# A change to a kernel

A Trainium2 kernel in raw Bass. Each change is traced through the code before it is run; then its result is given, and at the end why.

## The inputs

From the reference program:

~~~python
kernel_name = 'mk_conv_attn_hybrid_d2_conv_nchw512_r2_e72106'
~~~

The reference program's inputs, by name, type and shape:

~~~text
x: float32 [4, 256, 32, 32]
L0_conv_wq: float32 [32, 256]
L0_conv_bq: float32 [32]
L0_conv_wk: float32 [32, 256]
L0_conv_bk: float32 [32]
L0_conv_wv: float32 [256, 256]
L0_conv_bv: float32 [256]
L0_conv_gamma: float32 [1]
L1_attn_W1: float32 [256, 256]
L1_attn_W2: float32 [256, 256]
L1_attn_bias: float32 [256]
L1_ffn_expert_sel: float32 [32, 256]
L1_ffn_keys: float32 [32, 256, 64]
L1_ffn_values: float32 [32, 64, 256]
~~~

## The kernel

This version passes the check below. Parts that the changes do not touch are left out, as marked.

~~~python
import concourse.bass as bass
from concourse import mybir
from contextlib import ExitStack
F32 = mybir.dt.float32
F32R = mybir.dt.float32r
BF16 = mybir.dt.bfloat16
I32 = mybir.dt.int32
U32 = mybir.dt.uint32
ALU = mybir.AluOpType
ACT = mybir.ActivationFunctionType
AX = mybir.AxisListType
P = 128
B, C, H, W = 4, 256, 32, 32
HW = H * W
N = B * HW
TB = HW // P
NT = N // P
CH = C // P
QK = C // 8
WT = P // H
KB = W // WT
REACH = 32
NE, HID = 32, 64
CAP = N + P
ROW = C + 4
ID, WEIGHT, MEAN = C, C + 1, C + 2
HALF = P // 2
QUARTER = P // 4
SLOT_TILES = -(-(2 * N + NE * (QUARTER - 1)) // P)
MIN_FULL = (2 * N - NE * (P - 1)) // P
GROUP = 4
NB = 4
XB = 8
EARLY = 3
BY_ACT = 8
AHEAD = 5
FIRST_BY_SP = 2
SUMS = 4
SUM_ROWS = 8
TAIL_ROWS = 6
IN_PLACE = N - TAIL_ROWS * P
BLK = 8
LN_EPS = 1e-5
PB = NE * (HALF // BLK) // P
PR = NE * BLK // P
FILL_WARM = 6
DRAIN_WARM = 3
PLAN_WARM = 8
FIRST_WARM = 9
WARM = 14
PADROW = 2 * N
S_AV, S_TURN, S_MIX, S_NORM2, S_ROUTE, S_POS, S_SEND = 1, 2, 3, 4, 5, 6, 7
LAST = S_SEND
RB = 5
END_COPY = 6
LAST_FULL = 4
Q_STEP, K_STEP = 2, 3
def attention_moe(nc, x_cm, x_tok, wqk4, bqk4, wvT, bv, gamma, w1, w2, bias, selT, keys, values, out):
    slots_d = nc.dram_tensor("slot_rows", [NE * CAP + P, ROW], F32, kind="Internal").ap()
    with ExitStack() as ctx:
        def sb(name, shape, dt=F32):
            return ctx.enter_context(nc.sbuf_tensor(name, shape, dt))
        def ps(name, shape, dt=F32):
            return ctx.enter_context(nc.psum_tensor(name, shape, dt))
        def sem(name):
            return ctx.enter_context(nc.semaphore(name))
        wqk = sb("wqk", [P, CH, 5 * QK])
        bqk = sb("bqk", [4 * QK, 2])
        wv = sb("wv", [P, CH, C])
        gbv = sb("gbv", [P, C])
        gam = sb("gam", [P, 1])
        w12_hi = sb("w12_hi", [P, CH, 2, C], F32R)
        w12_lo = sb("w12_lo", [P, CH, 2, C], F32R)
        biasb = sb("biasb", [P, C])
        sels = sb("sels", [P, CH, NE])
        keys_s = sb("keys_s", [P, CH, NE, HID])
        values_s = sb("values_s", [P, NE, C])
        ident = sb("ident", [P, P])
        band = sb("band", [P, 2 * P])
        band_r = sb("band_r", [P, 2 * P], F32R)
        upper = sb("upper", [P, P], BF16)
        ones_b = sb("ones_b", [P, P], BF16)
        ones_f = sb("ones_f", [P, 4 * NE])
        warm = sb("warm", [P, 512], BF16)
        unused = sb("unused", [P, 1])
        iota_e = sb("iota_e", [P, 2, NE])
        lbase = sb("lbase", [P, 4, NE])
        ebase = lbase[:, 0, :]
        entry = sb("entry", [P, 2])
        twice = sb("twice", [P, 1])
        out_ids = sb("out_ids", [P, NT, 2])
        pad_rows = sb("pad_rows", [P, BLK, ROW])
        half_neg = sb("half_neg", [P, 1])
        xc_or_xin = sb("xc_or_xin", [P, max(2 * CH * HW, NB * GROUP * ROW)])
        xc = xc_or_xin[:, 0:2 * CH * HW].rearrange("p (b a n) -> p b a n", b=2, a=CH)
        q_s = sb("q_s", [P, 2, TB, H])
        k_s = sb("k_s", [P, 2, WT, KB, W])
        k_once = sb("k_once", [P, KB * W])
        vT = sb("vT", [P, 2, KB, C])
        xt = sb("xt", [P, 4, C])
        prob = sb("prob", [P, 2, KB * WT, W])
        gmax = sb("gmax", [P, 2, WT * KB])
        gsum = sb("gsum", [P, 2, WT * KB])
        ginv = sb("ginv", [P, 2, WT * KB])
        t1 = sb("t1", [P, 3, C])
        t1b = sb("t1b", [P, 3, C])
        squares = sb("squares", [P, C])
        eps_col = sb("eps_col", [P, 1])
        mv1 = sb("mv1", [P, 2, 2])
        rstd1 = sb("rstd1", [P, 2, 3])
        u1 = sb("u1", [P, 2, C])
        uT_hi = sb("uT_hi", [P, 2, CH, P], F32R)
        uT_lo = sb("uT_lo", [P, 2, CH, P], F32R)
        z_hi = sb("z_hi", [P, 3, C], F32R)
        z_lo = sb("z_lo", [P, 3, C], F32R)
        z_end = sb("z_end", [P, 2, C], F32R)
        band_end = sb("band_end", [P, P], F32R)
        t2 = sb("t2", [P, NT, C])
        w12 = t2[:, NT - 2 * CH:].rearrange("p (s a) n -> p s a n", s=2)
        w12_as = t2[:, NT - 2 * CH:].rearrange("p (s a) n -> p a s n", s=2)
        mv2 = sb("mv2", [P, 2, 2])
        rstd2 = sb("rstd2", [P, 2, 3])
        rows = sb("rows", [P, RB, 2, ROW])
        u2T = sb("u2T", [P, 2, CH, P])
        ex = sb("ex", [P, 2, NE])
        ex1 = sb("ex1", [P, 2, NE])
        sig = sb("sig", [P, 2, NE])
        top = sb("top", [P, 4, 8])
        topi = sb("topi", [P, 2, 8], U32)
        hot = sb("hot", [P, 2, 2, NE])
        hotb = sb("hotb", [P, 2, NE], BF16)
        seen = sb("seen", [P, NE], BF16)
        spot = sb("spot", [P, 2, NE])
        picked = sb("picked", [P, 2, 2, NE])
        slot = sb("slot", [P, RB, 2], I32)
        full_i = sb("full_i", [P, NE], I32)
        lists = sb("lists", [P, 4, NE])
        rest = sb("rest", [P, NE])
        over_half = sb("over_half", [P, NE])
        twice_rest = sb("twice_rest", [P, NE])
        quarters_i = sb("quarters_i", [P, NE], I32)
        tiles_i = sb("tiles_i", [P, NE], I32)
        plan_f = t1b.rearrange("p b n -> p (b n)")
        drow = plan_f[:, 0:4 * NE]
        plan_x = xt.rearrange("p b n -> p (b n)")
        tincl, texcl = (plan_x[:, (24 + 4 * i) * NE:(28 + 4 * i) * NE] for i in range(2))
# ... lines 147 to 174 left out
        QV = far - (-(XB - NB) * GROUP * ROW // C)
        xin_far = t2[:, far:].rearrange("p t n -> p (t n)")[:, 0:(XB - NB) * GROUP * ROW].rearrange(
            "p (b k r) -> p b k r", b=XB - NB, k=GROUP)
        dest = sb("dest", [P, 2 * NB, GROUP], I32)
# ... lines 179 to 184 left out
        vv = rows.rearrange("p t r n -> p (t r n)")[:, 0:4 * GROUP * C // 2].rearrange(
            "p (b k r n) -> p b k r n", b=2, k=GROUP // 2, r=2)
        hT_half = t2[:, 0:2 * GROUP * P // C].rearrange("p t n -> p (t n)").rearrange("p (b k n) -> p b k n", b=2, k=GROUP)
        vv_half = vv.rearrange("p b k r n -> p (b k r) n").rearrange("p (b k) n -> p b k n", k=GROUP)
        pads_as_keys = pad_rows.rearrange("p k r -> p (k r)")[:, 0:2 * GROUP * C].rearrange("p (t k a n) -> p t k a n", t=2, k=GROUP, a=CH)
        tail = xc_or_xin[:, 0:2 * TAIL_ROWS * C].rearrange("p (r n) -> p r n", r=2)
        yb = vT[:, :, :, :].rearrange("p a (b k) n -> p (a b) k n", k=GROUP)
        X = ps("X", [P, 2048])
        bank = [X[:, i * 512:(i + 1) * 512] for i in range(4)] + [ps(f"bank{i}", [P, 512])[:, :] for i in range(4, 8)]
        E = X.rearrange("p (w c) -> p w c", w=WT)[:, :, 0:KB * W]
        hz_p = bank[4]
        t2_p = bank[5][:, 0:C].rearrange("p (a n) -> p a n", a=CH)
        lg_p = bank[5][:, C + NE:C + 2 * NE]
        uT_p = bank[6][:, 0:C].rearrange("p (a n) -> p a n", a=CH)
        qk_p = bank[6][:, C:2 * C]
        av_p = bank[7][:, 0:C]
        v_p = bank[7][:, C:2 * C]
        first_k_p, first_q_p = [bank[4], bank[5]], bank[6][:, 0:TB * H]
        first_v_p = [bank[i][:, C:2 * C] for i in (7, 4, 5, 6)]
        BEFORE_E, BEFORE_SUM, BEFORE_E1 = 1, 3, 4
        cnt_p = bank[4][:, 0:NE]
        sched_p = bank[7][0:4, 0:P]
        T_p = [bank[q].rearrange("p (k a n) -> p k a n", k=2, a=CH) for q in range(2)]
        H_two = [bank[2 + b].rearrange("p (w k n) -> p w k n", w=GROUP // 2, k=2) for b in range(2)]
        H_half = [bank[2 + b].rearrange("p (k n) -> p k n", k=GROUP) for b in range(2)]
        Y_p = [[bank[i + side].rearrange("p (k n) -> p k n", k=GROUP // 2) for side in range(2)] for i in (6, 4)]
        ld_wqk, ld_bqk, ld_first = sem("ld_wqk"), sem("ld_bqk"), [sem(f"ld_first{c}") for c in range(2)]
        ld_wv, ld_wmix, ld_bcast, ld_keys = sem("ld_wv"), sem("ld_wmix"), sem("ld_bcast"), sem("ld_keys")
        ld_xc = [sem(f"ld_xc{i}") for i in range(2)]
        ld_xt = [sem(f"ld_xt{i}") for i in range(4)]
        pick_step, next_step, spare_done, warm_ready = sem("pick_step"), sem("next_step"), sem("spare_done"), sem("warm_ready")
        const_raw, const_done, gbv_done = sem("const_raw"), sem("const_done"), sem("gbv_done")
        k_spread = sem("k_spread")
        q_mm, k_mm, q_out, k_out, v_mm, v_out = sem("q_mm"), sem("k_mm"), sem("q_out"), sem("k_out"), sem("v_mm"), sem("v_out")
        e_mm, max_done, centred, exp_done = sem("e_mm"), sem("max_done"), sem("centred"), sem("exp_done")
        sum_done, inv_done, prob_done, av_mm = sem("sum_done"), sem("inv_done"), sem("prob_done"), sem("av_mm")
        t1_done, mv1_done, ve1_done = sem("t1_done"), sem("mv1_done"), sem("ve1_done")
        rstd1_done, u1_done, t1b_done = sem("rstd1_done"), sem("u1_done"), sem("t1b_done")
        w_hi_done, w_lo_done, uT_hi_done = sem("w_hi_done"), sem("w_lo_done"), sem("uT_hi_done")
        uT_mm, uT_lo_done, hz_mm, h_mm, t2_done = sem("uT_mm"), sem("uT_lo_done"), sem("hz_mm"), sem("h_mm"), sem("t2_done")
        band_done, z_hi_done, z_lo_done = sem("band_done"), sem("z_hi_done"), sem("z_lo_done")
        z_ended, end_clear = [sem(f"z_ended{i}") for i in range(2)], sem("end_clear")
        mv2_done, ve2_done, rstd2_done = sem("mv2_done"), sem("ve2_done"), sem("rstd2_done")
        u2_done, u2_copied, u2T_mm, u2T_out = sem("u2_done"), sem("u2_copied"), sem("u2T_mm"), sem("u2T_out")
        lg_mm, ex_done, ex1_done, sig_done = sem("lg_mm"), sem("ex_done"), sem("ex1_done"), sem("sig_done")
        top_done, topi_done, hot_done = sem("top_done"), sem("topi_done"), sem("hot_done")
        hotb_done, pos_mm, seen_done, spot_done = sem("hotb_done"), sem("pos_mm"), sem("seen_done"), sem("spot_done")
        picked_done, slot_done, cols_done = sem("picked_done"), sem("slot_done"), sem("cols_done")
        scattered = [sem(f"scattered{i}") for i in range(RB)]
        cnt_mm, plan, padr_done = sem("cnt_mm"), sem("plan"), sem("padr_done")
        sched_done, sched_mm, sched_out = sem("sched_done"), sem("sched_mm"), sem("sched_out")
        ld_rows = [sem(f"ld_rows{i}") for i in range(XB)]
        nmr1_done, nmr2_done, pads_done = sem("nmr1_done"), sem("nmr2_done"), sem("pads_done")
        mean_done, rebuilt = sem("mean_done"), sem("rebuilt")
        zeroed = sem("zeroed")
        cols_out, T_mm, T_out, H_mm, hid_out = sem("cols_out"), sem("T_mm"), sem("T_out"), sem("H_mm"), sem("hid_out")
# ... lines 241 to 244 left out
        def after(eng, s, n):
            if n > 0:
                eng.wait_ge(s, n)
        def loaded(eng, regs, words, largest):
            eng.reg_load(regs, words)
            return [eng.snap(r, min_val=0, max_val=largest) for r in regs]
        GROUPS = SLOT_TILES // GROUP
        NO_PAD_GROUPS = MIN_FULL // GROUP
        WHOLE_GROUPS = (2 * N - NE * (P - QUARTER)) // P // GROUP
        QUARTER_GROUPS = GROUPS - NE * QUARTER // P // GROUP
        def parts(n):
            return 1 if n < WHOLE_GROUPS else 2 if n < QUARTER_GROUPS else 4
        def rows_loaded(n):
            return 16 * GROUP * sum(parts(m) for m in range(n % XB, n + 1, XB))
        def row_buffer(n):
            return xin[:, n % XB] if n % XB < NB else xin_far[:, n % XB - NB]
        def tail_rows(r):
            return out[r * N + IN_PLACE:(r + 1) * N, :].rearrange("(p k) e -> p (k e)", k=TAIL_ROWS)
        def tail_half(i):
            return slice(i * TAIL_ROWS * C // 2, (i + 1) * TAIL_ROWS * C // 2)
        def sent_before(n):
            return 16 * GROUP * (n // NB)
        def all_sent(i):
            return 16 * GROUP * len(range(i, GROUPS, NB))
        def side_of(k):
            return slice((k % 2) * HID, (k % 2 + 1) * HID)
        def entries(what, n):
            if parts(n) == 4:
                at = (n - QUARTER_GROUPS) * 4 * GROUP
                return sched_i[2 * what + 1:2 * what + 2, at:at + 4 * GROUP]
            at = n * 2 * GROUP
            return sched_i[2 * what:2 * what + 1, at:at + 2 * GROUP]
        def entry_of(n, k, r):
            return k * max(parts(n), 2) + r
        def keys_at(n, k, r):
            if parts(n) == 1:
                return kk_two[:, n % 2, k // 2, :, side_of(k)]
            if parts(n) == 2:
                return kk_half[:, n % 2, k, :, side_of(r)]
            return quarter_keys(n, k, r // 2)[:, :, side_of(r)]
        def quarter_keys(n, k, two):
            return pads_as_keys[:, two, k] if n == QUARTER_GROUPS else kk_half[:, two, k]
        def quarter_values(n, k, two):
            return t2[:, QV + two * GROUP + k, :] if n == QUARTER_GROUPS else vv_half[:, two, k, :]
        def proj_work(s):
            b, j = s // TB + 1, s % TB
            return (b, j) if s >= 0 and b < B else None
        def end_copied(t):
            return 0 <= t < NT - LAST_FULL and t % TB < TB - 1
        def ends_copied(t):
            return len([n for n in range(t % 2, t + 1, 2) if end_copied(n)])
        def k_made(b):
            return 2 + b
        def tile(s, lag):
            return s - lag if 0 <= s - lag < NT else None
        def tiles(s, lag):
            if lag not in (S_MIX, S_NORM2, S_ROUTE):
                return [s - lag] if 0 <= s - lag < NT else []
            if s - lag == NT - 2:
                return [NT - 2, NT - 1]
            return [s - lag] if 0 <= s - lag < NT - 2 else []
        def hz_at(t):
            return bank[1 + t % 2] if t >= NT - 2 else hz_p
        def u2T_at(t):
            return bank[3][:, 0:C].rearrange("p (a n) -> p a n", a=CH) if t == NT - 1 else t2_p
        def pos_at():
            return bank[0][:, C:C + NE]
        def h_at(t):
            return hz_at(t)[:, 0:C]
        def z_at(t):
            return hz_at(t)[:, C:2 * C]
        def xc_loads(b):
            return 16 * (b // 2 + b % 2)
        def v_no(b, j):
            return b * KB + j
        def v_at(b, j):
            return bank[4][:, C:2 * C] if (b, j) == (1, 0) else v_p
        block = ctx.enter_context(nc.Block())
        @block.sync
        def _(sp):
            half = "(a p) n -> p a n"
            sp.dma_start(wqk[:, :, :], wqk4.rearrange(half, p=P)).then_inc(ld_wqk, 16)
            for c in range(2):
                sp.dma_start(xc[:, 0, :, c * HW // 2:(c + 1) * HW // 2],
                             x_cm[:, c * HW // 2:(c + 1) * HW // 2].rearrange(half, p=P)).then_inc(ld_first[c], 16)
            sp.dma_start(bqk[:, :], bqk4).then_inc(ld_bqk, 16)
            sp.dma_start(wv[:, :, :], wvT.rearrange(half, p=P)).then_inc(ld_wv, 16)
            sp.dma_start(gbv[:, :], bv.to_broadcast([P, C])).then_inc(ld_bcast, 16)
            sp.dma_start(gam[:, :], gamma.to_broadcast([P, 1])).then_inc(ld_bcast, 16)
            sp.dma_start(biasb[:, :], bias.to_broadcast([P, C])).then_inc(ld_bcast, 16)
            sp.dma_start(xc[:, 1, :, :], x_cm[:, HW:2 * HW].rearrange(half, p=P)).then_inc(ld_xc[1], 16)
            sp.dma_start(w12[:, 0], w1.rearrange(half, p=P)).then_inc(ld_wmix, 16)
            sp.dma_start(w12[:, 1], w2.rearrange(half, p=P)).then_inc(ld_wmix, 16)
            sp.dma_start(sels[:, :, :], selT.rearrange(half, p=P)).then_inc(ld_wmix, 16)
            def spread_k(b):
                sp.wait_ge(k_out, k_made(b))
                after(sp, e_mm, TB * (b - 1))
                for c in range(WT):
                    for g in range(WT):
                        sp.dma_start(k_s[c * QK:(c + 1) * QK, b % 2, g].rearrange("p j v -> p (j v)"),
                                     k_once[g * QK:(g + 1) * QK, :]).then_inc(k_spread, 16)
            def copy_end(t):
                sp.wait_ge(z_lo_done, t + 1)
                after(sp, h_mm, t)
                for part, z in enumerate((z_hi, z_lo)):
                    sp.dma_start(z_end[part * REACH:(part + 1) * REACH, t % 2, :].bitcast(F32),
                                 z[P - REACH:P, t % 3, :].bitcast(F32)).then_inc(z_ended[t % 2], 16)
            for t in range(NT):
                if t == 4:
                    sp.dma_start(keys_s[:, :, :, :], keys.rearrange("(a p) e h -> p a e h", p=P)).then_inc(ld_keys, 16)
                    for side in range(2):
                        sp.dma_start(values_s[side * HID:(side + 1) * HID, :, :], values).then_inc(ld_keys, 16)
                if t >= 4:
                    sp.wait_ge(t1_done, t - 3)
                sp.dma_start(xt[:, t % 4, :], x_tok[t * P:(t + 1) * P, :]).then_inc(ld_xt[t % 4], 16)
                if end_copied(t - END_COPY):
                    copy_end(t - END_COPY)
                if t % TB == TB - 1 and t // TB + 1 < B:
                    spread_k(t // TB + 1)
                b = t // TB + 2
                if t % TB == 4 and 2 <= b < B:
                    sp.wait_ge(v_mm, v_no(b - 2, KB - 1) + 1)
                    sp.wait_ge(q_mm, b - 1)
                    sp.wait_ge(k_mm, k_made(b - 2))
                    sp.dma_start(xc[:, b % 2, :, :],
                                 x_cm[:, b * HW:(b + 1) * HW].rearrange(half, p=P)).then_inc(ld_xc[b % 2], 16)
            for t in range(NT - END_COPY, NT):
                if end_copied(t):
                    copy_end(t)
            sp.wait_ge(const_done, 1)
            sp.dma_start(slots_d[NE * CAP:NE * CAP + P, :], pad_rows[:, 0, :]).then_inc(spare_done, 16)
            sp.wait_ge(spare_done, 16)
            sp.wait_ge(sched_out, 1)
            starts = [sp.alloc_register(f"start{k}") for k in range(4 * (GROUP - 1))]
            def load_group(n):
                if n == 0:
                    start = loaded(sp, starts[:FIRST_BY_SP], entries(1, n)[:, 0:2 * FIRST_BY_SP:2], NE * CAP)
                    for i in range(RB):
                        sp.wait_ge(scattered[i], 2 * 16 * len(range(i, NT, RB)))
                elif parts(n) == 1:
                    start = loaded(sp, starts[:GROUP], entries(1, n)[:, ::2], NE * CAP)
                else:
                    start = loaded(sp, starts[:parts(n) * (GROUP - 1)], entries(1, n)[:, 0:parts(n) * (GROUP - 1)], NE * CAP)
                if n == NB:
                    sp.wait_ge(u2_copied, NT)
                if n >= XB:
                    sp.wait_ge(cols_out, 2 * (n - XB) + 2)
                    sp.wait_ge(rebuilt, n - XB + 1)
                for k in range(FIRST_BY_SP if n == 0 else GROUP - 1 if n >= BY_ACT else GROUP):
                    if parts(n) == 1:
                        sp.dma_start(row_buffer(n)[:, k, :], slots_d[bass.ds(start[k], P), :]).then_inc(ld_rows[n % XB], 16)
                    else:
                        size = P // parts(n)
                        for r in range(parts(n)):
# ... lines 399 to 412 left out
        def _(pool):
# ... lines 414 to 466 left out
            def layer_norm_factors(t, mv_t, rstd, used, ve_done, rstd_done, nmr_done):
                pool.wait_ge(ve_done, t + 1)
                after(pool, used, t - 1)
                g.tensor_tensor(rstd[:, t % 2, 1:2], rstd[:, t % 2, 0:1], half_neg[:, :], ALU.pow).then_inc(rstd_done, 1)
                pool.wait_ge(rstd_done, t + 1)
                g.tensor_scalar(rstd[:, t % 2, 2:3], mv_t[:, 0:1], rstd[:, t % 2, 1:2], -1.0 / C,
                                ALU.mult, ALU.mult).then_inc(nmr_done, 1)
            def scatter_rows(t, r):
                g.indirect_dma_start(
                    out=slots_d, out_offset=bass.IndirectOffsetOnAxis(ap=slot[:, t % RB, r:r + 1], axis=0),
                    in_=rows[:, t % RB, r, :], in_offset=None).then_inc(scattered[t % RB], 16)
            def add_bias(t):
                if t == 0:
                    pool.wait_ge(ld_bcast, 48)
                pool.wait_ge(t1_done, t + 1)
                after(pool, t2_done, t - 2)
                g.tensor_tensor(t1b[:, t % 3], t1[:, t % 3], biasb[:, :], ALU.add).then_inc(t1b_done, 1)
            def rows_complete(t):
                pool.wait_ge(slot_done, t + 1)
                pool.wait_ge(cols_done, t + 1)
            def send(t):
                rows_complete(t)
                scatter_rows(t, 0)
                scatter_rows(t, 1)
            def scale_by_sums(t):
                pool.wait_ge(inv_done, t + 1)
                g.tensor_tensor(prob[:, t % 2], prob[:, t % 2],
                                ginv[:, t % 2].unsqueeze(2).to_broadcast([P, WT * KB, W]), ALU.mult).then_inc(prob_done, 1)
            def first_factors(t):
                layer_norm_factors(t, mv1[:, t % 2], rstd1, u1_done, ve1_done, rstd1_done, nmr1_done)
            def second_factors(t):
                layer_norm_factors(t, mv2[:, t % 2], rstd2, u2_copied, ve2_done, rstd2_done, nmr2_done)
# ... lines 499 to 512 left out
            def first_row(t):
                rows_complete(t)
                scatter_rows(t, 0)
            def second_row(t):
                scatter_rows(t, 1)
# ... lines 518 to 537 left out
            def fill_block(c):
                g.indirect_dma_start(
                    out=blocks_d, out_offset=bass.IndirectOffsetOnAxis(ap=pad_b_i[:, c:c + 1], axis=0),
                    in_=pad_rows[:, :, :].rearrange("p k c -> p (k c)"), in_offset=None,
                    bounds_check=NE * CAP // BLK - 1, oob_is_err=False).then_inc(pads_done, 16)
            def fill_row(c):
                g.indirect_dma_start(
                    out=slots_d, out_offset=bass.IndirectOffsetOnAxis(ap=pad_r_i[:, c:c + 1], axis=0),
                    in_=pad_rows[:, 0, :], in_offset=None,
                    bounds_check=NE * CAP - 1, oob_is_err=False).then_inc(pads_done, 16)
            for c in range(PR):
                fill_row(c)
            def send_group(n):
                pool.wait_ge(cols_out, 2 * n + 2)
                for k in range(GROUP):
                    pool.wait_ge(y_out, GROUP * n + k + 1)
                    g.indirect_dma_start(
                        out=out, out_offset=bass.IndirectOffsetOnAxis(ap=dest[:, n % (2 * NB), k:k + 1], axis=0),
                        in_=yb[:, n % NB, k, :], in_offset=None,
                        bounds_check=2 * N - 1, oob_is_err=False).then_inc(y_sent[n % NB], 16)
            pool.wait_ge(ld_rows[1], rows_loaded(1))
            for c in range(PB):
                fill_block(c)
            for n in range(GROUPS):
                send_group(n)
            for i in range(NB):
                pool.wait_ge(y_sent[i], all_sent(i))
            sums_d = [out[r * N:r * N + IN_PLACE, :].rearrange("(c n k) e -> c n (k e)", c=SUMS, k=SUM_ROWS) for r in range(2)]
            for c in range(SUMS):
                g.dma_start(sums_d[0][c], sums_d[1][c], accum_op=ALU.add,
                            max_dma_last_dim=4 * SUM_ROWS * C).then_inc(stored, 16)
        @block.scalar
        def _(act):
            a = nc.scalar
            def q_evac(b, src):
                act.wait_ge(q_mm, b + 1)
                after(act, e_mm, TB * (b - 1))
                a.activation(q_s[:, b % 2].rearrange("p t h -> p (t h)"), src, ACT.Identity, bias=bqk[:, 1:2]).then_inc(q_out, 1)
            def k_evac(b):
                act.wait_ge(k_mm, k_made(b))
                after(act, k_spread, 16 * WT * WT * (b - 1))
                a.activation(k_once.rearrange("p (j v) -> p j v", j=KB), qk_p.rearrange("p (v j) -> p j v", j=KB), ACT.Identity, bias=bqk[:, 0:1]).then_inc(k_out, 1)
            act.wait_ge(warm_ready, 1)
            a.activation(unused[:, :], warm[:, 0:1], ACT.Identity)
            act.wait_ge(ld_bqk, 16)
            q_evac(0, first_q_p)
            def first_norm(t):
                act.wait_ge(nmr1_done, t + 1)
                after(act, uT_mm, t - 1)
                a.activation(u1[:, t % 2], t1[:, t % 3], ACT.Identity, bias=rstd1[:, t % 2, 2:3],
                             scale=rstd1[:, t % 2, 1:2]).then_inc(u1_done, 1)
            def squared(x, mv_t, rstd_t, t, x_done, rstd_done, mv_done, ve_done):
                act.wait_ge(x_done, t + 1)
                after(act, ve_done, t)
                a.activation(squares[:, :], x, ACT.Square, bias=mv_t[:, 0:1], scale=-float(C),
                             accum_out=mv_t[:, 1:2]).then_inc(mv_done, 1)
                act.wait_ge(mv_done, t + 1)
                after(act, rstd_done, t - 1)
                a.activation(rstd_t[:, 0:1], mv_t[:, 1:2], ACT.Identity, bias=eps_col[:, 0:1], scale=1.0 / C ** 3).then_inc(ve_done, 1)
            def first_squares(t):
                squared(t1[:, t % 3], mv1[:, t % 2], rstd1[:, t % 2], t, t1_done, rstd1_done, mv1_done, ve1_done)
            def second_squares(t):
                squared(t2[:, t], mv2[:, t % 2], rstd2[:, t % 2], t, t2_done, rstd2_done, mv2_done, ve2_done)
            def turned(t):
                act.wait_ge(uT_mm, t + 1)
                after(act, hz_mm, t - 1)
                a.activation(uT_hi[:, t % 2], uT_p, ACT.Copy).then_inc(uT_hi_done, 1)
            def z_high(t):
                act.wait_ge(hz_mm, t + 1)
                after(act, h_mm, t - 1)
                if end_copied(t - 3):
                    act.wait_ge(z_ended[(t - 3) % 2], 32 * ends_copied(t - 3))
                a.activation(z_hi[:, t % 3], z_at(t), ACT.Copy).then_inc(z_hi_done, 1)
            def second_turned(t):
                act.wait_ge(u2T_mm, t + 1)
                after(act, lg_mm, t - 1)
                a.activation(u2T[:, t % 2], u2T_at(t), ACT.Copy).then_inc(u2T_out, 1)
            def logits_exp(t):
                act.wait_ge(lg_mm, t + 1)
                after(act, ex1_done, t - 1)
                a.activation(ex[:, t % 2], lg_p, ACT.Exp, scale=-1.0).then_inc(ex_done, 1)
            def second_copy(t):
                a.activation(rows[:, t % RB, 1, 0:C], t2[:, t], ACT.Identity, bias=rstd2[:, t % 2, 2:3],
                             scale=rstd2[:, t % 2, 1:2]).then_inc(u2_copied, 1)
            def second_norm(t):
                act.wait_ge(nmr2_done, t + 1)
                after(act, scattered[t % RB], 32 * (t // RB))
                a.activation(rows[:, t % RB, 0, 0:C], t2[:, t], ACT.Identity, bias=rstd2[:, t % 2, 2:3],
                             scale=rstd2[:, t % 2, 1:2]).then_inc(u2_done, 1)
            def second_factors_kept(t):
                a.activation(rows[:, t % RB, 0, MEAN + 1:MEAN + 2], rstd2[:, t % 2, 0:1], ACT.Copy,
                             scale=rstd2[:, t % 2, 1:2])
                a.activation(rows[:, t % RB, 0, MEAN:MEAN + 1], mv2[:, t % 2, 0:1], ACT.Copy, scale=1.0 / C).then_inc(mean_done, 1)
            def columns_written(t):
                a.activation(rows[:, t % RB, :, ID], out_ids[:, t, :], ACT.Copy)
                act.wait_ge(top_done, t + 1)
                a.activation(rows[:, t % RB, :, WEIGHT], top[:, t % 4, 0:2], ACT.Copy).then_inc(cols_done, 1)
            for s in range(NT):
# ... lines 636 to 658 left out
                work = proj_work(s)
                if work and work[1] == Q_STEP:
                    q_evac(work[0], qk_p)
                elif work and work[1] == K_STEP:
                    k_evac(work[0])
                for t in tiles(s, S_NORM2):
# ... lines 665 to 713 left out
            def transposed(n):
                for q in range(2):
                    act.wait_ge(T_mm, 2 * n + q + 1)
                    if n >= 2:
                        act.wait_ge(H_mm, n - 1)
                    a.activation(uT[:, n % 2, 2 * q:2 * q + 2], T_p[q], ACT.Copy).then_inc(T_out, 1)
            def residual(n):
                after(act, y_sent[n % NB], sent_before(n))
                act.wait_ge(ld_rows[n % XB], rows_loaded(n))
                for k in range(GROUP):
                    done = a.activation(yb[:, n % NB, k, :], row_buffer(n)[:, k, 0:C], ACT.Identity,
                                        bias=row_buffer(n)[:, k, MEAN:MEAN + 1], scale=row_buffer(n)[:, k, MEAN + 1:MEAN + 2])
                done.then_inc(rebuilt, 1)
            experts = [act.alloc_register(f"keys_expert{k}") for k in range(4 * GROUP)]
# ... lines 728 to 739 left out
            def keys_copied(n):
                expert = loaded(act, experts[:entry_of(n, GROUP, 0)], entries(0, n), NE - 1)
                if n >= 2:
                    act.wait_ge(H_mm, n - 1)
                for k in range(GROUP):
                    for r in range(parts(n)):
                        done = a.activation(keys_at(n, k, r), keys_s[:, :, bass.ds(expert[entry_of(n, k, r)], 1), :].rearrange(
                            "p a e n -> p a (e n)"), ACT.Copy)
                done.then_inc(keys_out, 1)
# ... lines 749 to 779 left out
        def _(dve):
            v = nc.vector
            def first_k_evac(c):
                dve.wait_ge(k_mm, c + 1)
                v.tensor_scalar(k_s[:, 0, :, :, c * W // 2:(c + 1) * W // 2],
                                first_k_p[c].rearrange("p (v j g) -> p g j v", g=WT, j=KB),
                                bqk[:, 0:1], None, ALU.add).then_inc(k_out, 1)
            def v_evac(b, j):
                dve.wait_ge(v_mm, v_no(b, j) + 1)
                after(dve, av_mm, TB * (b - 1))
                src = first_v_p[j % len(first_v_p)] if b == 0 else v_at(b, j)
                v.scalar_tensor_tensor(out=vT[:, b % 2, j, :], in0=src, scalar=gam[:, 0:1], in1=gbv[:, :],
                                       op0=ALU.mult, op1=ALU.add).then_inc(v_out, 1)
# ... lines 793 to 798 left out
            def z_low(t):
                dve.wait_ge(z_hi_done, t + 1)
                v.tensor_tensor(z_lo[:, t % 3], z_at(t), z_hi[:, t % 3].bitcast(F32), ALU.subtract).then_inc(z_lo_done, 1)
            def first_sum(t):
                dve.wait_ge(av_mm, t + 1)
                dve.wait_ge(ld_xt[t % 4], 16 * (t // 4 + 1))
                after(dve, t1b_done, t - 2)
                after(dve, u1_done, t - 2)
                after(dve, nmr1_done, t - 1)
                v.scalar_tensor_tensor(out=t1[:, t % 3], in0=av_p, scalar=1.0, in1=xt[:, t % 4], op0=ALU.mult, op1=ALU.add,
                                       accum_out=mv1[:, t % 2, 0:1]).then_inc(t1_done, 1)
            def turned_low(t):
                dve.wait_ge(uT_hi_done, t + 1)
                v.tensor_tensor(uT_lo[:, t % 2], uT_p, uT_hi[:, t % 2].bitcast(F32), ALU.subtract).then_inc(uT_lo_done, 1)
            def second_sum(t):
                dve.wait_ge(h_mm, t + 1)
                dve.wait_ge(t1b_done, t + 1)
                after(dve, mean_done, t - 1)
                v.scalar_tensor_tensor(out=t2[:, t], in0=h_at(t), scalar=1.0, in1=t1b[:, t % 3], op0=ALU.mult, op1=ALU.add,
                                       accum_out=mv2[:, t % 2, 0:1]).then_inc(t2_done, 1)
            def chosen(t):
                dve.wait_ge(topi_done, t + 1)
                v.tensor_tensor(hot[:, t % 2], iota_e[:, 0:2, :], topi[:, t % 2, 0:2].unsqueeze(2).to_broadcast([P, 2, NE]),
                                ALU.is_equal).then_inc(hot_done, 1)
            def both_chosen(t):
                dve.wait_ge(hot_done, t + 1)
                after(dve, pos_mm, t - 1)
                v.tensor_tensor(hotb[:, t % 2], hot[:, t % 2, 0], hot[:, t % 2, 1], ALU.add).then_inc(hotb_done, 1)
            def place(t):
                dve.wait_ge(pos_mm, t + 1)
                v.tensor_tensor(spot[:, t % 2], pos_at(), ebase[:, :], ALU.add).then_inc(spot_done, 1)
                if t < NT - 1:
                    v.tensor_tensor(seen[:, :], seen[:, :], hotb[:, t % 2], ALU.add).then_inc(seen_done, 1)
            def entry_rows(t):
                dve.wait_ge(spot_done, t + 1)
                v.tensor_tensor(picked[:, t % 2], hot[:, t % 2],
                                spot[:, t % 2].unsqueeze(1).to_broadcast([P, 2, NE]), ALU.mult).then_inc(picked_done, 1)
            def rows_of_slots(t):
                dve.wait_ge(picked_done, t + 1)
                after(dve, scattered[t % RB], 32 * (t // RB))
                with nc.allow_low_precision(reason="a sum of whole numbers below 2**24, written as int32"):
                    v.tensor_reduce(slot[:, t % RB], picked[:, t % 2], AX.X, ALU.add).then_inc(slot_done, 1)
            for s in range(NT):
                work = proj_work(s - 1)
                if work and s > 1:
                    v_evac(work[0], work[1])
                for t in tiles(s, S_NORM2):
                    z_low(t)
                dve.wait_ge(e_mm, s + 1)
                v.tensor_reduce(gmax[:, s % 2].rearrange("p (w j) -> p w j", w=WT), E.rearrange("p w (j v) -> p w j v", v=W),
                                AX.X, ALU.max).then_inc(max_done, 1)
                dve.wait_ge(max_done, s + 1)
                after(dve, av_mm, s - 1)
                v.tensor_tensor(prob[:, s % 2].rearrange("p (j w) v -> p w j v", w=WT), E.rearrange("p w (j v) -> p w j v", v=W),
                                gmax[:, s % 2].rearrange("p (w j) -> p w j", w=WT).unsqueeze(3)
                                .to_broadcast([P, WT, KB, W]), ALU.subtract).then_inc(centred, 1)
                if s == 0:
                    dve.wait_ge(ld_bcast, 48)
# ... lines 857 to 884 left out
                if s == 0:
                    for j in range(BEFORE_SUM, KB):
                        v_evac(0, j)
                    dve.wait_ge(const_done, 1)
# ... lines 889 to 898 left out
            def place_rows(t):
                place(t)
                entry_rows(t)
                rows_of_slots(t)
            def plus_one(t):
                dve.wait_ge(ex_done, t + 1)
                v.tensor_scalar(ex1[:, t % 2], ex[:, t % 2], 1.0, None, ALU.add).then_inc(ex1_done, 1)
            def sigmoid(t):
                dve.wait_ge(ex1_done, t + 1)
                v.reciprocal(sig[:, t % 2], ex1[:, t % 2]).then_inc(sig_done, 1)
            def two_best(t):
                dve.wait_ge(sig_done, t + 1)
                after(dve, cols_done, t - 3)
                v.max(top[:, t % 4], sig[:, t % 2]).then_inc(top_done, 1)
            def best_places(t):
                dve.wait_ge(top_done, t + 1)
                v.max_index(topi[:, t % 2], top[:, t % 4], sig[:, t % 2]).then_inc(topi_done, 1)
            def last_bias(t):
                dve.wait_ge(t1b_done, NT - S_MIX)
                dve.wait_ge(t1_done, t + 1)
                after(dve, t2_done, t - 2)
                v.tensor_tensor(t1b[:, t % 3], t1[:, t % 3], biasb[:, :], ALU.add).then_inc(t1b_done, 1)
# ... lines 921 to 1063 left out
            def hidden(n):
# ... lines 1065 to 1070 left out
                for r in range(2):
# ... lines 1072 to 1074 left out
                    elif parts(n) == 4:
                        into, given = (x.rearrange("p k (j q s) -> p k j q s", j=2, q=2) for x in (hT_half[side, n % 2], H_half[n % 2][side]))
                        v.tensor_scalar(into[:, :, :, r], given[:, :, :, r], 0.0, None, ALU.max).then_inc(hid_out, 1)
                    else:
                        tokens = slice(r * HALF, (r + 1) * HALF)
                        v.tensor_scalar(hT_half[side, n % 2, :, tokens], H_half[n % 2][side, :, tokens], 0.0, None,
                                        ALU.max).then_inc(hid_out, 1)
            def columns(n):
                dve.wait_ge(ld_rows[n % XB], rows_loaded(n))
                after(dve, y_sent[n % NB], sent_before(n - NB))
                v.tensor_copy(dest[:, n % (2 * NB), :], row_buffer(n)[:, :, ID]).then_inc(cols_out, 1)
                v.tensor_copy(wgt[:, n % (2 * NB), :], row_buffer(n)[:, :, WEIGHT]).then_inc(cols_out, 1)
            def weighted(n):
                dve.wait_ge(cols_out, 2 * n + 2)
                dve.wait_ge(rebuilt, n + 1)
                dve.wait_ge(Y_mm, n + 1)
                for k in range(GROUP):
                    v.scalar_tensor_tensor(out=yb[:, n % NB, k, :], in0=Y_p[n % 2][k % 2][:, k // 2, :],
                                           scalar=wgt[:, n % (2 * NB), k:k + 1], in1=yb[:, n % NB, k, :],
                                           op0=ALU.mult, op1=ALU.add).then_inc(y_out, 1)
            experts = [dve.alloc_register(f"values_expert{k}") for k in range(4 * GROUP)]
            def values_copied(n):
# ... lines 1097 to 1101 left out
                for k in range(GROUP):
                    for r in range(parts(n)):
                        side = side_of(k if parts(n) == 1 else r)
                        into = (vv[side, n % 2, k // 2, 0, :] if parts(n) == 1 else vv_half[side, n % 2, k, :] if parts(n) == 2
                                else quarter_values(n, k, r // 2)[side])
                        done = v.tensor_copy(into, values_s[side, bass.ds(expert[entry_of(n, k, r)], 1), :].rearrange("p e n -> p (e n)"))
                done.then_inc(values_out, 1)
# ... lines 1109 to 1113 left out
                columns(n)
                hidden(n)
                weighted(n)
                values_copied(n + 1)
            for n in range(EARLY, GROUPS):
                if n > EARLY:
                    weighted(n - 1)
                hidden(n)
                columns(n)
                if n + 1 < GROUPS:
                    values_copied(n + 1)
            weighted(GROUPS - 1)
            for r in range(2):
                dve.wait_ge(ld_tail[r], 16)
            for i in range(2):
                v.tensor_tensor(tail[:, 0, tail_half(i)], tail[:, 0, tail_half(i)], tail[:, 1, tail_half(i)],
                                ALU.add).then_inc(tail_added, 1)
        @block.tensor
        def _(pe):
            m = nc.tensor
            def first_k_proj(c):
                for a in range(CH):
                    mm = m.matmul(first_k_p[c], wqk[:, a, 0:4 * QK], xc[:, 0, a, c * 512:(c + 1) * 512],
                                  start=(a == 0), stop=(a == CH - 1))
                mm.then_inc(k_mm, 1)
            def k_proj(b):
                for a in range(CH):
                    tokens = xc[:, b % 2, a, :].rearrange("p (v j g) -> p g v j", g=WT, j=KB)
                    for g in range(WT):
                        mm = m.matmul(qk_p[g * QK:(g + 1) * QK, :], wqk[:, a, 0:QK], tokens[:, g],
                                      start=(a == 0), stop=(a == CH - 1))
                mm.then_inc(k_mm, 1)
            def q_proj(b, dst):
                for a in range(CH):
                    tokens = xc[:, b % 2, a, :].rearrange("p (t w h) -> p w t h", w=WT, h=H)
                    for c in range(WT):
                        mm = m.matmul(dst[c * QK:(c + 1) * QK, :], wqk[:, a, 4 * QK:5 * QK], tokens[:, c],
                                      start=(a == 0), stop=(a == CH - 1))
                mm.then_inc(q_mm, 1)
            def v_proj(b, j, dst):
                if b > 0 and j == 0:
                    pe.wait_ge(ld_xc[b % 2], xc_loads(b))
                terms = [(xc[:, b % 2, a, j * P:(j + 1) * P], wv[:, a, :]) for a in range(CH)]
                for i, (x, w) in enumerate(terms):
                    mm = m.matmul(dst, x, w, start=(i == 0), stop=(i == len(terms) - 1))
                mm.then_inc(v_mm, 1)
            def first_v_proj(j):
                after(pe, v_out, max(0, j + 1 - len(first_v_p)))
                if j == 1:
                    pe.wait_ge(k_out, 1)
                elif j == 2:
                    pe.wait_ge(k_out, 2)
                elif j == 3:
                    pe.wait_ge(q_out, 1)
                v_proj(0, j, first_v_p[j % len(first_v_p)])
# ... lines 1169 to 1176 left out
            def energies(t):
                b, tb = t // TB, t % TB
                after(pe, centred, t)
                after(pe, spot_done, t - S_SEND)
                pe.wait_ge(q_out, b + 1)
                if b == 0:
                    pe.wait_ge(k_out, k_made(b))
                else:
                    pe.wait_ge(k_spread, 16 * WT * WT * b)
                for c in range(WT):
                    for g in range(WT):
                        at = slice(c * QK, (c + 1) * QK)
                        mm = m.matmul(E[g * H:(g + 1) * H, c, :], q_s[at, b % 2, tb, :],
# ... lines 1190 to 1197 left out
            energies(1)
            for j in range(BEFORE_E1, KB):
                first_v_proj(j)
            pe.wait_ge(const_done, 1)
# ... lines 1202 to 1213 left out
            def mix(t):
                pe.wait_ge(uT_lo_done, t + 1)
                if t < NT - 2:
                    after(pe, t2_done, t)
                else:
                    pe.wait_ge(centred, NT)
                pe.wait_ge(w_lo_done, 1)
# ... lines 1221 to 1225 left out
            def second_turn(t):
                pe.wait_ge(u2_done, t + 1)
                if t < NT - 1:
                    after(pe, u2T_out, t)
                    after(pe, ex_done, t)
                else:
                    pe.wait_ge(centred, NT)
                for a in range(CH):
                    mm = m.transpose(u2T_at(t)[:, a, :], rows[:, t % RB, 0, a * P:(a + 1) * P], ident[:, :])
                mm.then_inc(u2T_mm, 1)
            def memory(t):
                pe.wait_ge(z_lo_done, t + 1)
                pe.wait_ge(band_done, 1)
                terms = [(band_r[:, 0:P], z[:, t % 3, :]) for z in (z_hi, z_lo)]
                if end_copied(t - 1):
                    pe.wait_ge(end_clear, 1)
                    pe.wait_ge(z_ended[(t - 1) % 2], 32 * ends_copied(t - 1))
                    terms.append((band_end[:, :], z_end[:, (t - 1) % 2, :]))
                elif t % TB > 0:
                    terms += [(band_r[:, P:2 * P], z[:, (t - 1) % 3, :]) for z in (z_hi, z_lo)]
                for i, (b_, z) in enumerate(terms):
                    mm = m.matmul(h_at(t), b_, z, start=False, stop=(i == len(terms) - 1), skip_group_check=True)
                mm.then_inc(h_mm, 1)
            def logits(t):
                pe.wait_ge(u2T_out, t + 1)
                after(pe, ex_done, t)
                for a in range(CH):
                    mm = m.matmul(lg_p, u2T[:, t % 2, a, :], sels[:, a, :], start=(a == 0), stop=(a == CH - 1))
                mm.then_inc(lg_mm, 1)
            def attend(t):
                b = t // TB
                pe.wait_ge(prob_done, t + 1)
                pe.wait_ge(v_out, min(t + 1 + TB, B * KB) if t > 0 else KB)
                after(pe, t1_done, t)
                pr = prob[:, t % 2].rearrange("p (j w) v -> p j (w v)", w=WT)
                for j in range(KB):
                    mm = m.matmul(av_p, pr[:, j, :], vT[:, b % 2, j, :], start=(j == 0), stop=(j == KB - 1))
                mm.then_inc(av_mm, 1)
            def turn(t):
                pe.wait_ge(u1_done, t + 1)
                after(pe, uT_lo_done, t)
                for a in range(CH):
                    mm = m.transpose(uT_p[:, a, :], u1[:, t % 2, a * P:(a + 1) * P], ident[:, :])
                mm.then_inc(uT_mm, 1)
            for s in range(NT):
                if s > 2:
                    energies(s)
                if s == S_MIX:
                    pe.wait_ge(v_out, KB + 1)
                    for _ in range(FILL_WARM):
                        m.matmul(bank[4], warm[:, 0:P], warm[:, :], start=True, stop=True)
# ... lines 1277 to 1286 left out
                work = proj_work(s)
                if work and work[1] in (Q_STEP, K_STEP):
                    b, j = work
                    after(pe, uT_lo_done, s - S_TURN)
                    if j == Q_STEP:
                        q_proj(b, qk_p)
                    else:
                        pe.wait_ge(q_out, b + 1)
                        k_proj(b)
# ... lines 1296 to 1304 left out
                for t in tiles(s, S_TURN):
                    if work and work[1] == Q_STEP:
                        pe.wait_ge(q_out, work[0] + 1)
                    elif work and work[1] == K_STEP:
                        pe.wait_ge(k_out, k_made(work[0]))
                    turn(t)
            def kept_warm(n):
                pe.wait_ge(t1_done, NT)
                for _ in range(n):
                    m.matmul(bank[7], ones_b[:, :], warm[:, :], start=True, stop=True)
# ... lines 1315 to 1350 left out
            def transposes(n):
                pe.wait_ge(ld_rows[n % XB], rows_loaded(n))
                for q in range(2):
                    if n >= 1:
                        pe.wait_ge(T_out, 2 * (n - 1) + q + 1)
                    for k in (2 * q, 2 * q + 1):
                        for a in range(CH):
                            mm = m.transpose(T_p[q][:, k % 2, a, :], row_buffer(n)[:, k, a * P:(a + 1) * P], ident[:, :])
                    mm.then_inc(T_mm, 1)
            def hidden(n):
# ... lines 1361 to 1370 left out
                elif parts(n) == 2:
                    for k in range(GROUP):
                        for a in range(CH):
                            mm = m.matmul(H_half[n % 2][:, k], kk_half[:, n % 2, k, a, :], uT[:, n % 2, k, a, :],
                                          start=(a == 0), stop=(a == CH - 1))
                else:
                    for k in range(GROUP):
                        for two in range(2):
# ... lines 1379 to 1383 left out
            def outputs(n):
# ... lines 1385 to 1390 left out
                if parts(n) == 4:
                    for k in range(GROUP):
                        for two in range(2):
                            slots = slice(two * HALF, (two + 1) * HALF)
                            mm = m.matmul(Y_p[n % 2][k % 2][slots, k // 2, :], hT_half[:, n % 2, k, slots],
                                          quarter_values(n, k, two), start=True, stop=True)
                for k in range(GROUP if parts(n) < 4 else 0):
                    h, w = ((hT[side_of(k), n % 2, k // 2], vv[side_of(k), n % 2, k // 2, 0, :]) if parts(n) == 1
                            else (hT_half[:, n % 2, k], vv_half[:, n % 2, k, :]))
                    mm = m.matmul(Y_p[n % 2][k % 2][:, k // 2, :], h, w, start=True, stop=True)
                mm.then_inc(Y_mm, 1)
            transposes(0)
            for n in range(EARLY):
                hidden(n)
                transposes(n + 1)
                outputs(n)
            transposes(EARLY + 1)
            for n in range(EARLY, QUARTER_GROUPS - 1):
                hidden(n)
                if n > EARLY:
                    outputs(n - 1)
                transposes(n + 2)
            hidden(QUARTER_GROUPS - 1)
            outputs(QUARTER_GROUPS - 2)
            for n in range(QUARTER_GROUPS, GROUPS):
                outputs(n - 1)
                hidden(n)
                if n + 1 < GROUPS:
                    transposes(n + 1)
            outputs(GROUPS - 1)
def kernel(**inputs):
    import numpy as np
    import concourse.bacc as bacc
    from concourse.bass_utils import run_bass_kernel_spmd
    a = {k: np.asarray(v) for k, v in inputs.items()}
    x = a["x"]
    laid = {
        "x_cm": x.transpose(1, 0, 3, 2).reshape(C, N),
        "x_tok": x.reshape(B, C, HW).transpose(0, 2, 1).reshape(N, C),
        "wqk4": np.concatenate([a["L0_conv_wk"]] * 4 + [a["L0_conv_wq"]], axis=0).T,
        "bqk4": np.stack([np.tile(a["L0_conv_bk"], 4), np.tile(a["L0_conv_bq"], 4)], axis=1),
        "wvT": a["L0_conv_wv"].T,
        "bv": a["L0_conv_bv"].reshape(1, C),
        "gamma": a["L0_conv_gamma"].reshape(1, 1),
        "w1": a["L1_attn_W1"],
        "w2": a["L1_attn_W2"],
        "bias": a["L1_attn_bias"].reshape(1, C),
        "selT": a["L1_ffn_expert_sel"].T,
        "keys": a["L1_ffn_keys"].transpose(1, 0, 2),
        "values": a["L1_ffn_values"].transpose(1, 0, 2),
    }
    laid = {k: np.ascontiguousarray(v) for k, v in laid.items()}
    nc = bacc.Bacc("TRN2", target_bir_lowering=False, num_devices=1)
    args = [nc.dram_tensor(k, v.shape, mybir.dt.from_np(v.dtype), kind="ExternalInput").ap() for k, v in laid.items()]
    args.append(nc.dram_tensor("out", [2 * N, C], F32, kind="ExternalOutput").ap())
    attention_moe(nc, *args)
    r = run_bass_kernel_spmd(nc, [laid], core_ids=[0])
    tokens = r.results[0]["out"][0:N]
    return tokens.reshape(B, HW, C).transpose(0, 2, 1).reshape(B, C, H, W)
~~~

## The check

Each version is built for the chip and then run in the instruction-level simulator with its race detector on. The run must end, and the outputs must be finite and agree with the reference within bounds. A version can fail by a data race, a semaphore race, a deadlock, NaN or inf, wrong values, a read of memory that it has not written, or a refusal by the build. The simulator fills memory that was never written with NaN and refuses most reads of bytes that still belong to an earlier tile.

## Change 1, to the kernel above

~~~diff
--- before.py
+++ after.py
@@ -104,6 +104,8 @@
         ginv = sb("ginv", [P, 2, WT * KB])
         t1 = sb("t1", [P, 3, C])
         t1b = sb("t1b", [P, 3, C])
+        with nc.sbuf_tensor("z_lo", [P, 3, C], F32R) as z_lo:
+            pass
         squares = sb("squares", [P, C])
         eps_col = sb("eps_col", [P, 1])
         mv1 = sb("mv1", [P, 2, 2])
@@ -112,7 +114,7 @@
         uT_hi = sb("uT_hi", [P, 2, CH, P], F32R)
         uT_lo = sb("uT_lo", [P, 2, CH, P], F32R)
         z_hi = sb("z_hi", [P, 3, C], F32R)
-        z_lo = sb("z_lo", [P, 3, C], F32R)
+        spare_lo = sb("spare_lo", [P, 2, C])
         z_end = sb("z_end", [P, 2, C], F32R)
         band_end = sb("band_end", [P, P], F32R)
         t2 = sb("t2", [P, NT, C])
~~~

### Trace

1. The diff, hunk by hunk.
 - Hunk 1: between `t1b` and `squares`, `z_lo` `[P, 3, C]` F32R is entered with its own `with` and left at once by `pass`.
 - Hunk 2: the `z_lo` line held by `ctx` goes; `spare_lo` `[P, 2, C]` F32 stands in its place, with no printed use. No semaphore, PSUM bank, loop or wait changes.

2. Space and name. `z_lo` takes 3*256*4 = 3072 bytes per partition; `spare_lo` takes 2048. The bytes held go down by 1024, so no space fault arises. The Python name `z_lo` stays bound after the block, so `z_low`, `memory` and `copy_end` still find it. Shape and dtype are unchanged, so every operand stays legal. This closes.

3. Which bytes does `z_lo` name after the `with` exits? The tensor is deallocated on exit, and the next allocations are `squares`, `eps_col`, `mv1`, `rstd1`, `u1`. They begin where `z_lo` began, given a stack of allocations. Offsets without padding: `squares` 0..1023, `eps_col` 1024..1027, `mv1` 1028..1043, `rstd1` 1044..1067, `u1` 1068..3115. Padding would move these slightly. So slot 0 of `z_lo` (0..1023) is `squares`; slot 1 (1024..2047) covers `eps_col`, `mv1`, `rstd1` and part of `u1`; slot 2 lies in `u1`. All of these are live for the whole token loop.

4. Could the lifetimes happen to be disjoint through existing waits? Take slot 0. `z_low(0)` writes it at s = 4 (S_NORM2 = 4) and raises `z_lo_done` to 1. Its readers are PE `memory(0)` and the DMA of `copy_end(0)`, since `end_copied(0)` holds: 0 < NT - LAST_FULL = 28 and 0 % 8 < 7. `copy_end(0)` is reached at SP trip t = 6, after `t1_done` >= 3 and `z_lo_done` >= 1, and reads `z[P - REACH:P, 0, :]`, partitions 96 to 127.

5. Against it stands ACT: `a.activation(squares[:, :], x, ACT.Square, ...)` in `squared`, on all 128 partitions. For `first_squares(3)` its waits are `t1_done` >= 4 and `ve1_done` >= 3. DVE issues `first_sum(3)` after `z_low(0)` if the left-out DVE lines keep the lag S_AV = 1; neither wait concerns the DMA.

6. Does ACT learn that the DMA finished before that write? The only printed ACT wait on `z_ended` is in `z_high`: `act.wait_ge(z_ended[(t - 3) % 2], 32 * ends_copied(t - 3))`. For tile 0 that is `z_high(3)`, value 32. But `z_high(3)` needs `hz_mm` >= 4, hence `mix(3)`, `uT_lo_done` 4, `turn(3)`, `u1_done` 4, and so `first_squares(3)` earlier. That wait comes too late for `first_squares(3)`. In the other direction SP waits for `z_lo_done` and `t1_done`, and at trip 4 for `v_mm`, `q_mm` and `k_mm`, none raised by the `squares` write. The DMA read and the ACT write of the same bytes are therefore unordered.

7. A middle trip: `z_low(4)` writes slot 1 at s = 8. Pool reads `rstd[:, t % 2, 0:1]` and writes `rstd[:, t % 2, 1:2]` for tiles near t = 6, and ACT reads `eps_col[:, 0:1]` as a bias. `z_low` waits for `z_hi_done` alone, with nothing from Pool. The Pool accesses to `rstd1` and the DVE write are ordered by no printed line aimed at them; this is a second likely race.

8. What of the values? `eps_col` is used by every `squared` call, and the first write to slot 1, `z_low(1)`, replaces it with low parts of z. `u1` and `z_lo` also overwrite each other. Wrong results would follow as well, if the run got that far and the simulator did not first refuse a read of bytes that belong to another tensor.

9. Could a deadlock come first? No wait or increment moved, so every semaphore still counts as before. The low parts are written before they are read, so no byte read through `z_lo` is unwritten. Calls of `memory` and the ACT loop order are left out; that `z_high(3)` comes after `first_squares(3)` in step 6 uses only the dependency chain through `hz_mm` and does not need them.

10. Forecast: the released `z_lo` shares bytes with `squares`, `eps_col`, `mv1`, `rstd1` and `u1`. The unordered pair of `copy_end(0)` against `squares` is met during the run, ahead of the value comparison. The race detector is expected to report a data race first; wrong values rank second, and a builder refusal of a released tensor is a lesser possibility.

Verdict before the run: it fails with a data race (chance of passing: 3 in 100).

### Result

The version failed with a data race.

~~~text
RaceCondition: Single-core race (core 0)
WRITE(z_lo) without proper synchronization with prior op WRITE(squares) which is Activation instruction #21, but this WRITE is only synchronized with Activation instructions through #20.
Prior Instruction I-2167 : ACT Activation wait:S[ve1_done]>=2 out=[dt.float32@squares_set:[[256, 128], [1, 256]], dt.float32@mv1_set+1:[[4, 128], [1, 1]]] in=[dt.float32@t1_set+512:[[768, 128], [1, 256]], dt.float32@mv1_set:[[4, 128], [1, 1]], -256, 0] func=ActivationFunctionType.Square  update:S[mv1_done]++1
Current Instruction I-5077 : DVE TensorTensor wait:S[z_hi_done]>=1 out=[dt.float32r@z_lo_set:[[768, 128], [1, 256]]] in=[dt.float32@bank4_set+256:[[512, 128], [1, 256]], dt.float32@z_hi_set:[[768, 128], [1, 256]]] op=AluOpType.subtract  update:S[z_lo_done]++1
~~~

## Why change 1 failed

Another version passed the same check. Against the failing version (the hunks that bear on the fault; 7 others are left out):

~~~diff
--- before.py
+++ after.py
@@ -104,8 +104,6 @@
         ginv = sb("ginv", [P, 2, WT * KB])
         t1 = sb("t1", [P, 3, C])
         t1b = sb("t1b", [P, 3, C])
-        with nc.sbuf_tensor("z_lo", [P, 3, C], F32R) as z_lo:
-            pass
         squares = sb("squares", [P, C])
         eps_col = sb("eps_col", [P, 1])
         mv1 = sb("mv1", [P, 2, 2])
@@ -114,11 +112,12 @@
         uT_hi = sb("uT_hi", [P, 2, CH, P], F32R)
         uT_lo = sb("uT_lo", [P, 2, CH, P], F32R)
         z_hi = sb("z_hi", [P, 3, C], F32R)
-        spare_lo = sb("spare_lo", [P, 2, C])
+        z_lo = sb("z_lo", [P, 3, C], F32R)
         z_end = sb("z_end", [P, 2, C], F32R)
         band_end = sb("band_end", [P, P], F32R)
         t2 = sb("t2", [P, NT, C])
         w12 = t2[:, NT - 2 * CH:].rearrange("p (s a) n -> p s a n", s=2)
+        xk = t2[:, NT - 2 * CH - TB:NT - 2 * CH].rearrange("p (a k) n -> p a (k n)", a=CH)
         w12_as = t2[:, NT - 2 * CH:].rearrange("p (s a) n -> p a s n", s=2)
         mv2 = sb("mv2", [P, 2, 2])
         rstd2 = sb("rstd2", [P, 2, 3])
~~~

The `with nc.sbuf_tensor("z_lo", ...) as z_lo: pass` block frees the 3072 bytes per partition at once. The name `z_lo` still points at them, so `squares` and the following tensors take the same bytes. The deciding rule comes from the allocation code and the message: a tensor left by its context no longer owns its bytes, and no wait was written to order its users with those of the new tensors; only some pairs are ordered, by waits that serve other data.

I-2167 is `first_squares(2)`: it waits for `ve1_done` >= 2 and reads `t1` at +512, which is slot 2. I-5077 is `z_low(0)`: it waits for `z_hi_done` >= 1 and reads `bank4` at +256. That wait covers Activation instructions through #20, and the `squares` write is #21, so the two writes are unordered. `z_high(0)` is likely at #20 or before; the ACT loop order is left out.

The repair deletes the `with` block and replaces `spare_lo` by `z_lo = sb("z_lo", [P, 3, C], F32R)`, held by `ctx` to the end. This is a cure: the bytes become private.

A chip would be harmed (not run). `memory(0)` and `copy_end(0)` can read squares in place of low parts, and `z_low(1)` overwrites `eps_col`. The Trainium skill's architecture page calls unsynchronised access to the same memory a real hazard.

The trace in hindsight. The forecast was right. Step 3 decided it by laying `squares` over slot 0 of `z_lo`; the message confirms that overlap. The reported pair differs from the one in step 6: it is `z_low(0)` writing against the write of `first_squares(2)`, not the DMA read of `copy_end(0)` against `first_squares(3)`. Both follow from the same freed bytes, and the trace never tested the reported one.

Step 5 rested on a guess about the left-out DVE order, and step 9 allowed for left-out lines. The result settles that the build accepts the released tensor, the lesser doubt of step 10. The races of steps 6 and 7 and the overwritten `eps_col` of step 8 were not reported; the passing version lacks them, since its `z_lo` is held throughout.

To carry over. When a change moves a tensor into its own `with` that closes before the uses, list the tensors allocated next, lay them over its bytes, and check the first write through the stale name against each engine that writes those tensors.
